# Reordered start-up: adapter selection split by half, id load and pool loads resequenced, second-half input split and down-LoRA preparation moved

A Trainium2 kernel in raw Bass, reviewed for correctness before it was run.

## The reference

~~~python
import numpy as np
import jax
import jax.numpy as jnp
def _softmax(x, axis=-1):
    return jax.nn.softmax(x, axis=axis)
def _gelu(x):
    return jax.nn.gelu(x, approximate=True)
def _silu(x):
    return jax.nn.silu(x)
def _sigmoid(x):
    return jax.nn.sigmoid(x)
def _layernorm(x, axis=-1, eps=1e-05):
    m = jnp.mean(x, axis=axis, keepdims=True)
    v = jnp.var(x, axis=axis, keepdims=True)
    return (x - m) / jnp.sqrt(v + eps)
def _scatter_add(tgt, idx, src, axis=0):
    return tgt.at[idx].add(src)
def _segment_sum(src, seg, n):
    return jax.ops.segment_sum(src, seg, n)
kernel_name = 'mk_adaln_ffn_d2_seqx_r8_45d0e5'
def setup_inputs(seed: int=0):
    np.random.seed(seed)
    _w = jnp.asarray
    def _rec_inputs():
        import jax
        import jax.numpy as jnp
        _rk = jax.random.key(seed)
        x = 7.22e-05 + 1 * jax.random.normal(jax.random.fold_in(_rk, 1), (8, 128, 512), jnp.float32)
        _lenS = 128 - jax.random.randint(jax.random.fold_in(_rk, 7), (8,), 0, max(1, 128 // 4) + 1, jnp.int32)
        _lenS2 = 128 - jax.random.randint(jax.random.fold_in(_rk, 8), (8,), 0, max(1, 128 // 4) + 1, jnp.int32)
        itok_B_2_6 = jax.random.randint(jax.random.fold_in(_rk, 11), (8,), 2, 7, jnp.int32)
        itok_B_0_7 = jax.random.randint(jax.random.fold_in(_rk, 12), (8,), 0, 8, jnp.int32)
        return (x, itok_B_2_6, itok_B_0_7)
    x, itok_B_2_6, itok_B_0_7 = _rec_inputs()
    def _L0_cond_setup():
        import jax, jax.numpy as jnp
        import numpy as np
        B, N, H, F = (4, 64, 512, 1376)
        L, R, RANK = (1, 16, 16)
        SCALE = 0.5
        key = jax.random.key(seed)
        ks = jax.random.split(key, 12)
        nrm = lambda k, shape, fan: jax.random.normal(k, shape, jnp.float32) * fan ** (-0.5)
        inp = {'x': jax.random.normal(ks[0], (B, N, H), jnp.float32), 'W_gate': nrm(ks[1], (F, H), H), 'W_up': nrm(ks[2], (F, H), H), 'W_down': nrm(ks[3], (H, F), F), 'A_gate': nrm(ks[4], (L, R, RANK, H), H), 'B_gate': nrm(ks[5], (L, R, F, RANK), RANK), 'A_up': nrm(ks[6], (L, R, RANK, H), H), 'B_up': nrm(ks[7], (L, R, F, RANK), RANK), 'A_down': nrm(ks[8], (L, R, RANK, F), F), 'B_down': nrm(ks[9], (L, R, H, RANK), RANK), 'lora_indices': jax.random.randint(ks[10], (B,), 0, R), 'layer_idx': 0}
        return inp
    _L0_cond_all = _L0_cond_setup()
    _L0_cond_in = {k: v for k, v in _L0_cond_all.items() if k in ('W_gate', 'W_up', 'W_down', 'A_gate', 'B_gate', 'A_up', 'B_up', 'A_down', 'B_down')}
    del _L0_cond_all
    def _L0_ffn_setup():
        import jax, jax.numpy as jnp
        import numpy as np
        BLOCK_SIZE = 64
        OUT_F, IN_F = (512, 512)
        def dequantize(qweights, scales, block_size=BLOCK_SIZE):
            shape = qweights.shape
            n = qweights.size
            flat = qweights.reshape(-1)
            pad = -n % block_size
            if pad:
                flat = jnp.pad(flat, (0, pad))
            blocks = flat.reshape(-1, block_size).astype(scales.dtype) * scales
            return blocks.reshape(-1)[:n].reshape(shape)
        key = jax.random.key(seed)
        k_x, k_w, k_s, k_b = jax.random.split(key, 4)
        x = jax.random.normal(k_x, (4, 256, 512), dtype=jnp.float32)
        quantized_weights = jax.random.randint(k_w, (OUT_F, IN_F), -128, 128, dtype=jnp.int32).astype(jnp.int8)
        n_blocks = (OUT_F * IN_F + BLOCK_SIZE - 1) // BLOCK_SIZE
        scale_values = jax.random.uniform(k_s, (n_blocks, 1), minval=0.001, maxval=0.02, dtype=jnp.float32)
        bias = jax.random.normal(k_b, (OUT_F,), dtype=jnp.float32) * 0.02
        return {'x': x, 'quantized_weights': quantized_weights, 'scale_values': scale_values, 'bias': bias}
    _L0_ffn_all = _L0_ffn_setup()
    _L0_ffn_in = {k: v for k, v in _L0_ffn_all.items() if k in ('quantized_weights', 'scale_values', 'bias')}
    del _L0_ffn_all
    def _L1_cond_setup():
        import jax, jax.numpy as jnp
        import numpy as np
        TOP_K = 2
        LANG_BIAS = 5.0
        SCALING = 32.0 / 16.0
        LANGUAGE_PAD_ID = -1
        key = jax.random.key(seed)
        ks = jax.random.split(key, 6)
        B, T, D, O, E, R = (4, 256, 512, 512, 8, 16)
        x = jax.random.normal(ks[0], (B, T, D), dtype=jnp.float32)
        language_ids = jax.random.randint(ks[1], (B,), 0, E).astype(jnp.int64)
        W = jax.random.normal(ks[2], (O, D), dtype=jnp.float32) * (1.0 / np.sqrt(D))
        Wr = jax.random.normal(ks[3], (E, D), dtype=jnp.float32) * (1.0 / np.sqrt(D))
        A = jax.random.normal(ks[4], (E, R, D), dtype=jnp.float32) * (1.0 / np.sqrt(D))
        Bm = jax.random.normal(ks[5], (O, R), dtype=jnp.float32) * 0.0
        Bm = jnp.broadcast_to(Bm, (E, O, R)) + jax.random.normal(ks[5], (E, O, R), dtype=jnp.float32) * 0.02
        return {'x': x, 'language_ids': language_ids, 'W': W, 'Wr': Wr, 'A': A, 'B': Bm}
    _L1_cond_all = _L1_cond_setup()
    _L1_cond_in = {k: v for k, v in _L1_cond_all.items() if k in ('W', 'Wr', 'A', 'B')}
    del _L1_cond_all
    def _L1_ffn_setup():
        import jax, jax.numpy as jnp
        import numpy as np
        NUM_EXPERTS = 8
        TOP_K = 2
        RANK = 16
        LORA_ALPHA = 32
        SCALING = LORA_ALPHA / RANK
        key = jax.random.key(seed)
        ks = jax.random.split(key, 6)
        B, S, D_IN, D_OUT = (4, 256, 512, 512)
        x = jax.random.normal(ks[0], (B, S, D_IN), dtype=jnp.float32)
        W_base = jax.random.normal(ks[1], (D_OUT, D_IN), dtype=jnp.float32) * 0.02
        b_base = jax.random.normal(ks[2], (D_OUT,), dtype=jnp.float32) * 0.02
        W_router = jax.random.normal(ks[3], (NUM_EXPERTS, D_IN), dtype=jnp.float32) * 0.02
        A = jax.random.normal(ks[4], (NUM_EXPERTS, RANK, D_IN), dtype=jnp.float32) * 0.02
        Bm = jax.random.normal(ks[5], (D_OUT, RANK), dtype=jnp.float32) * 0.02
        Bm = jnp.broadcast_to(Bm, (NUM_EXPERTS, D_OUT, RANK)) * jnp.arange(1, NUM_EXPERTS + 1, dtype=jnp.float32)[:, None, None] * 0.2
        return {'x': x, 'W_base': W_base, 'b_base': b_base, 'W_router': W_router, 'A': A, 'B': Bm}
    _L1_ffn_all = _L1_ffn_setup()
    _L1_ffn_in = {k: v for k, v in _L1_ffn_all.items() if k in ('W_base', 'b_base', 'W_router', 'A', 'B')}
    del _L1_ffn_all
    return {'x': x, 'itok_B_2_6': itok_B_2_6, 'itok_B_0_7': itok_B_0_7, 'L0_cond_W_gate': _L0_cond_in['W_gate'], 'L0_cond_W_up': _L0_cond_in['W_up'], 'L0_cond_W_down': _L0_cond_in['W_down'], 'L0_cond_A_gate': _L0_cond_in['A_gate'], 'L0_cond_B_gate': _L0_cond_in['B_gate'], 'L0_cond_A_up': _L0_cond_in['A_up'], 'L0_cond_B_up': _L0_cond_in['B_up'], 'L0_cond_A_down': _L0_cond_in['A_down'], 'L0_cond_B_down': _L0_cond_in['B_down'], 'L0_ffn_quantized_weights': _L0_ffn_in['quantized_weights'], 'L0_ffn_scale_values': _L0_ffn_in['scale_values'], 'L0_ffn_bias': _L0_ffn_in['bias'], 'L1_cond_W': _L1_cond_in['W'], 'L1_cond_Wr': _L1_cond_in['Wr'], 'L1_cond_A': _L1_cond_in['A'], 'L1_cond_B': _L1_cond_in['B'], 'L1_ffn_W_base': _L1_ffn_in['W_base'], 'L1_ffn_b_base': _L1_ffn_in['b_base'], 'L1_ffn_W_router': _L1_ffn_in['W_router'], 'L1_ffn_A': _L1_ffn_in['A'], 'L1_ffn_B': _L1_ffn_in['B']}
def reference(x, itok_B_2_6, itok_B_0_7, L0_cond_W_gate, L0_cond_W_up, L0_cond_W_down, L0_cond_A_gate, L0_cond_B_gate, L0_cond_A_up, L0_cond_B_up, L0_cond_A_down, L0_cond_B_down, L0_ffn_quantized_weights, L0_ffn_scale_values, L0_ffn_bias, L1_cond_W, L1_cond_Wr, L1_cond_A, L1_cond_B, L1_ffn_W_base, L1_ffn_b_base, L1_ffn_W_router, L1_ffn_A, L1_ffn_B):
    import jax
    import jax.numpy as jnp
    def _L0_cond_ref(x, W_gate, W_up, W_down, A_gate, B_gate, A_up, B_up, A_down, B_down, lora_indices, layer_idx):
        import jax, jax.numpy as jnp
        import numpy as np
        B, N, H, F = (4, 64, 512, 1376)
        L, R, RANK = (1, 16, 16)
        SCALE = 0.5
        def lora_add(base, inp, A, B):
            Ab = A[layer_idx][lora_indices]
            Bb = B[layer_idx][lora_indices]
            t = jnp.einsum('bri,bni->bnr', Ab, inp)
            return base + jnp.einsum('bor,bnr->bno', Bb, t) * SCALE
        gate = lora_add(jnp.einsum('bnh,fh->bnf', x, W_gate), x, A_gate, B_gate)
        up = lora_add(jnp.einsum('bnh,fh->bnf', x, W_up), x, A_up, B_up)
        act = jax.nn.silu(gate) * up
        down = lora_add(jnp.einsum('bnf,hf->bnh', act, W_down), act, A_down, B_down)
        return down
    def _L0_ffn_ref(x, quantized_weights, scale_values, bias):
        import jax, jax.numpy as jnp
        import numpy as np
        BLOCK_SIZE = 64
        OUT_F, IN_F = (512, 512)
        def dequantize(qweights, scales, block_size=BLOCK_SIZE):
            shape = qweights.shape
            n = qweights.size
            flat = qweights.reshape(-1)
            pad = -n % block_size
            if pad:
                flat = jnp.pad(flat, (0, pad))
            blocks = flat.reshape(-1, block_size).astype(scales.dtype) * scales
            return blocks.reshape(-1)[:n].reshape(shape)
        w_fp = dequantize(quantized_weights, scale_values)
        return jnp.einsum('bsi,oi->bso', x, w_fp) + bias
    def _L1_cond_ref(x, language_ids, W, Wr, A, B):
        import jax, jax.numpy as jnp
        import numpy as np
        TOP_K = 2
        LANG_BIAS = 5.0
        SCALING = 32.0 / 16.0
        LANGUAGE_PAD_ID = -1
        base = jnp.einsum('btd,od->bto', x, W)
        E = Wr.shape[0]
        logits = jnp.einsum('btd,ed->bte', x.astype(jnp.float32), Wr.astype(jnp.float32))
        expert_targets = language_ids
        valid = expert_targets >= 0
        tgt = jnp.where(valid, expert_targets, 0)
        bias = jax.nn.one_hot(tgt, E, dtype=logits.dtype) * LANG_BIAS
        bias = jnp.where(valid[:, None], bias, 0.0)
        logits = logits + bias[:, None, :]
        topw, topi = jax.lax.top_k(logits, TOP_K)
        weights = jax.nn.softmax(topw, axis=-1)
        gates = jnp.sum(jax.nn.one_hot(topi, E, dtype=weights.dtype) * weights[..., None], axis=-2)
        gates = gates.astype(x.dtype)
        h = jnp.einsum('btd,erd->bter', x, A)
        lora_out = jnp.einsum('bter,bte,eor->bto', h, gates, B)
        return base + SCALING * lora_out
    def _L1_ffn_ref(x, W_base, b_base, W_router, A, B):
        import jax, jax.numpy as jnp
        import numpy as np
        NUM_EXPERTS = 8
        TOP_K = 2
        RANK = 16
        LORA_ALPHA = 32
        SCALING = LORA_ALPHA / RANK
        bs, seq, d_in = x.shape
        T = bs * seq
        xf = x.reshape(T, d_in)
        base = xf @ W_base.T + b_base
        logits = xf @ W_router.T
        rw, sel = jax.lax.top_k(logits, TOP_K)
        rw = jax.nn.softmax(rw, axis=-1)
        onehot = jax.nn.one_hot(sel, NUM_EXPERTS, dtype=rw.dtype)
        w = jnp.einsum('tk,tke->te', rw, onehot)
        h = jnp.einsum('td,erd->ter', xf, A)
        lora = jnp.einsum('ter,te,eor->to', h, w, B) * SCALING
        return (base + lora).reshape(bs, seq, -1)
    x = x + _L0_ffn_ref(_L0_cond_ref(x, L0_cond_W_gate, L0_cond_W_up, L0_cond_W_down, L0_cond_A_gate, L0_cond_B_gate, L0_cond_A_up, L0_cond_B_up, L0_cond_A_down, L0_cond_B_down, itok_B_2_6, 0), L0_ffn_quantized_weights, L0_ffn_scale_values, L0_ffn_bias)
    x = x + _L1_ffn_ref(_L1_cond_ref(x, itok_B_0_7, L1_cond_W, L1_cond_Wr, L1_cond_A, L1_cond_B), L1_ffn_W_base, L1_ffn_b_base, L1_ffn_W_router, L1_ffn_A, L1_ffn_B)
    return x
_drawn_inputs = setup_inputs
def setup_inputs(seed=0):
    import zlib
    import numpy as np
    out = dict(_drawn_inputs(seed))
    spreads = {}
    factors = {'L0_ffn_bias': 43.351, 'L1_ffn_b_base': 64.0}
    for name, (base, spread) in spreads.items():
        noise = np.random.default_rng([zlib.crc32(name.encode()), seed]).standard_normal(out[name].shape)
        drawn = base * np.exp(spread * noise) if base else spread * noise
        out[name] = jnp.asarray(drawn.astype(out[name].dtype))
    for name, factor in factors.items():
        out[name] = (out[name] * factor).astype(out[name].dtype)
    return out
~~~

## The kernel before

This version passed the check below.

Parts that the change does not touch are left out, as marked.

~~~python
from contextlib import ExitStack
import concourse.bass as bass
from concourse import mybir
F32 = mybir.dt.float32
F32R = mybir.dt.float32r
I32 = mybir.dt.int32
I8 = mybir.dt.int8
U32 = mybir.dt.uint32
ALU = mybir.AluOpType
ACT = mybir.ActivationFunctionType
P = 128
B = 8
D = 512
KD = D // P
HALVES = 2
HS = B // HALVES
TOK = HS * P
F = 1376
FC = -(-F // P)
RANK = 16
ADAPTERS = 16
E = 8
PAIR = 2 * RANK
GU = 2 * KD * P
AG = 2 * KD * RANK
LW = KD * D + KD * P + D
LORA_SCALE = 0.5
LANG_BIAS = 5.0
STEPS = HALVES * FC
LOOPED = 4
RC = PAIR + E
C_PAIR, C_DOWN, C_ID, C_IOTA, C_BIAS = 0, 256, 768, 896, 904
CONSTS = 912
def build(nc, x, ids, consts, a_sel, b_gu, b_dn, w_ffn, q_w, q_scale, routers, l1_w, out):
    with ExitStack() as ctx:
        def sem(name):
            return ctx.enter_context(nc.semaphore(name))
        def sb(name, shape, dt=F32, where=ctx):
            return where.enter_context(nc.sbuf_tensor(name, shape, dt))
        ids_sb = sb("ids_sb", [1, 8], I32)
        lang_i = sb("lang_i", [P, B], I32)
        lang_f = sb("lang_f", [P, B])
        cst = sb("cst", [P, CONSTS])
        XF = sb("XF", [P, KD, HALVES * TOK])
        PH = sb("PH", [P, KD, HALVES * TOK], F32R)
        PL = sb("PL", [P, KD, HALVES * TOK], F32R)
# ... lines 47 to 50 left out
        QH = sb("QH", [P, KD, D], F32R)
        QL = sb("QL", [P, KD, D], F32R)
        rt_raw = sb("rt_raw", [P, 2, KD, E])
        RT = sb("RT", [P, 2, KD, RC], F32R)
# ... lines 55 to 60 left out
        early = ctx.enter_context(ExitStack())
        w_raw = [sb(f"w_raw{i}", [P, GU + D], where=early) for i in range(2)]
        GUH = [sb(f"GUH{i}", [P, 2, KD, P], F32R, early) for i in range(2)]
        GUL = [sb(f"GUL{i}", [P, 2, KD, P], F32R, early) for i in range(2)]
        WDH = [sb(f"WDH{i}", [P, D], F32R, early) for i in range(2)]
        WDL = [sb(f"WDL{i}", [P, D], F32R, early) for i in range(2)]
        b_raw = [sb(f"b_raw{i}", [PAIR, 2, 2 * P], where=early) for i in range(2)]
        BGU = [sb(f"BGU{i}", [3 * PAIR, 2, 2 * P], F32R, early) for i in range(2)]
        sel_raw = sb("sel_raw", [P, B, AG + FC * RANK], where=early)
        a_raw = sel_raw[:, :, 0:AG].rearrange("p b (k r) -> p b k r", r=RANK)
        ad_raw = sel_raw[:, :, AG:].rearrange("p b (c r) -> p b c r", r=RANK)
        ADN = [sb(f"ADN{i}", [P, 2, HS * RANK], F32R, early) for i in range(2)]
        bd_raw = sb("bd_raw", [HS * RANK, HALVES, D], where=early)
        BD1 = sb("BD1", [P, HALVES, D], F32R, early)
        BD2 = sb("BD2", [P, HALVES, D], F32R, early)
        AH = sb("AH", [P, HALVES, 2 * KD, HS, RANK], F32R, early)
        AL = sb("AL", [P, HALVES, 2 * KD, HS, RANK], F32R, early)
        TM = sb("TM", [P, TOK], where=early)
        TH = sb("TH", [P, TOK], F32R, early)
        TL = sb("TL", [P, TOK], F32R, early)
        RGU = sb("RGU", [3 * PAIR, HALVES, 2, 2, 2 * P], F32R, early)
        TDM = sb("TDM", [P, TOK], where=early)
        TD1 = sb("TD1", [P, TOK], F32R, early)
        TD2 = sb("TD2", [P, TOK], F32R, early)
        sil = [sb(f"sil{i}", [P, TOK], where=early) for i in range(2)]
        act_f = [sb(f"act_f{i}", [P, TOK], where=early) for i in range(2)]
        ACH = [sb(f"ACH{i}", [P, TOK], F32R, early) for i in range(2)]
        ACL = [sb(f"ACL{i}", [P, TOK], F32R, early) for i in range(2)]
        early.close()
        UH = sb("UH", [P, KD, HALVES * TOK], F32R)
        UL = sb("UL", [P, KD, HALVES * TOK], F32R)
        LH = [sb(f"LH{i}", [P, LW], F32R) for i in range(2)]
        LL = [sb(f"LL{i}", [P, LW], F32R) for i in range(2)]
        hid = sb("hid", [P, TOK])
        gh = sb("gh", [P, TOK])
        GHH = sb("GHH", [P, TOK], F32R)
        GHL = sb("GHL", [P, TOK], F32R)
        route_t = sb("route_t", [RC, TOK])
        part_l = sb("part_l", [P, HS, E])
        logit = sb("logit", [P, HS, E])
        top8 = sb("top8", [P, HS, E])
        top8_i = sb("top8_i", [P, HS, E], U32)
        top2_f = sb("top2_f", [P, HS, 2])
        gap = sb("gap", [P, HS, 1])
        gap_e = sb("gap_e", [P, HS, 1])
        half_sum = sb("half_sum", [P, HS, 1])
        gate2 = sb("gate2", [P, HS, 2])
        onehot = sb("onehot", [P, HS, 2, E])
        chosen = sb("chosen", [P, HS, 2, E])
        gates = sb("gates", [P, HS, E])
        gates_r = sb("gates_r", [P, HS, E, RANK])
        PB = [ctx.enter_context(nc.psum_tensor(f"bank{i}", [P, TOK], F32)) for i in range(8)]
        GATE, UP, TDN, TGU = PB[4], PB[5], PB[6], PB[7]
        ROUTE, HID, GATET, LOGITS = PB[4:8]
        ids_in, x_in, cst_in, lang_in = sem("ids_in"), [sem(f"x_in{k}") for k in range(KD + 1)], sem("cst_in"), sem("lang_in")
        a_in, bd_in, q_in, rt_in, gu0_in = sem("a_in"), sem("bd_in"), sem("q_in"), sem("rt_in"), sem("gu0_in")
        w_in, b_in = [sem("w_in0"), sem("w_in1")], [sem("b_in0"), sem("b_in1")]
        first_w_in = [sem("first_w_in0"), sem("first_w_in1")]
        l1_in = [sem("l1_in0"), sem("l1_in1")]
        x_hi, x_split = sem("x_hi"), sem("x_split")
        a_hi, a_split = sem("a_hi"), sem("a_split")
        gu0_hi, gu0_split, warm_zero = sem("gu0_hi"), sem("gu0_split"), sem("warm_zero")
        gu_hi, gu_split, b_hi, b_split = sem("gu_hi"), sem("gu_split"), sem("b_hi"), sem("b_split")
        dn_hi, dn_split = sem("dn_hi"), sem("dn_split")
        bd_hi, bd_split = sem("bd_hi"), sem("bd_split")
        t_done, t_masked, t_hi, t_rest, r_hi, r_rest = (sem(n) for n in ("t_done", "t_masked", "t_hi", "t_rest", "r_hi", "r_rest"))
        gu_done, silu_done, act_done, act_hi, act_split = (sem(n) for n in ("gu_done", "silu_done", "act_done", "act_hi", "act_split"))
        dn_done, td_done, td_masked, td_hi, td_split, td_shift = (sem(n) for n in ("dn_done", "td_done", "td_masked", "td_hi", "td_split", "td_shift"))
        d_done, d_hi, d_split = sem("d_done"), sem("d_hi"), sem("d_split")
        q_prod, q_hi, q_split, rt_zero, rt_hi, rt_split = (sem(n) for n in ("q_prod", "q_hi", "q_split", "rt_zero", "rt_hi", "rt_split"))
        f_done, x2_done, u_hi, u_split = (sem(n) for n in ("f_done", "x2_done", "u_hi", "u_split"))
        l1_hi, l1_split = sem("l1_hi"), sem("l1_split")
        route_done, route_copied, logits_done, gap_done, exp_done, gates_done = (sem(n) for n in ("route_done", "route_copied", "logits_done", "gap_done", "exp_done", "gates_done"))
        hid_done, hid_copied, gatet_done, gh_done, gh_hi, gh_split = (sem(n) for n in ("hid_done", "hid_copied", "gatet_done", "gh_done", "gh_hi", "gh_split"))
        o_done, y_hi, y_split, x3_done, stored = (sem(n) for n in ("o_done", "y_hi", "y_split", "x3_done", "stored"))
        chain = sem("chain")
        def half(h):
            return slice(h * TOK, (h + 1) * TOK)
        def f32(ap):
            return ap.bitcast(F32)
        def gate_bank(s):
            return PB[0] if isinstance(s, int) and s == 1 else GATE
        def up_bank(s):
            return PB[1] if isinstance(s, int) and s == 1 else UP
        def dyn(i):
            return bass.DynSlice(i, 1)
        def steps(eng, h, step, first=2, turns=LOOPED):
            with eng.Fori(0, turns) as i:
                for j in range(2):
                    k = h * FC + first + j
                    step(i * 2 + (first + j), i * 2 + k, k % 2, i + k // 2)
        def one_step(h, c, step):
            s = h * FC + c
            step(c, s, s % 2, s // 2)
        block = ctx.enter_context(nc.Block())
        @block.sync
        def _(sp):
            sp.dma_start(w_raw[0][:, 0:GU], w_ffn[0, :, 0:GU]).then_inc(gu0_in, 16)
            for k in range(KD):
                sp.dma_start(XF[:, k, half(0)], x[0, :, k, :]).then_inc(x_in[k], 16)
            sp.wait_ge(ids_in, 16)
            who = [sp.value_load(ids_sb[0:1, b:b + 1], min_val=0, max_val=ADAPTERS - 1) for b in range(B)]
            for b in range(B):
                sp.dma_start(sel_raw[:, b:b + 1, :], a_sel[dyn(who[b])].rearrange("a p n -> p a n")).then_inc(a_in, 16)
            def load_b(c, par, h):
                for i in range(HS):
                    sp.dma_start(b_raw[par][RANK * (i % 2):RANK * (i % 2) + RANK, i // 2, :],
                                 b_gu[dyn(who[h * HS + i]), c].rearrange("a c r n -> r (a c n)")).then_inc(b_in[par], 16)
            load_b(slice(0, 1), 0, 0)
            load_b(slice(1, 2), 1, 0)
            for b in range(B):
                sp.dma_start(bd_raw[RANK * (b % HS):RANK * (b % HS) + RANK, b // HS, :],
                             b_dn[dyn(who[b])].rearrange("a r n -> r (a n)")).then_inc(bd_in, 16)
            def load(h):
                def step(c, s, par, turn):
                    sp.wait_ge(dn_split, s - 1)
                    sp.dma_start(w_raw[par][:, :], w_ffn[dyn(c)].rearrange("a p n -> p (a n)")).then_inc(w_in[par], 16)
                    sp.wait_ge(b_split, s - 1)
                    load_b(dyn(c), par, h)
                return step
            steps(sp, 0, load(0))
            one_step(0, FC - 1, load(0))
            sp.dma_start(q_i32[:, :, :], q_w[:, :, :]).then_inc(q_in, 16)
            sp.dma_start(q_sc[:, :, :], q_scale[:, :, :]).then_inc(q_in, 16)
            sp.dma_start(rt_raw[:, :, :, :], routers[:, :, :, :]).then_inc(rt_in, 16)
            sp.dma_start(l1_raw[:, :], l1_w[0]).then_inc(l1_in[0], 16)
            steps(sp, 1, load(1), first=0, turns=LOOPED + 1)
            one_step(1, FC - 1, load(1))
            sp.wait_ge(l1_split, 4)
            sp.dma_start(l1_raw[:, :], l1_w[1]).then_inc(l1_in[1], 16)
            for h in range(HALVES):
                for o in range(KD):
                    sp.wait_ge(x3_done, h * KD + o + 1)
                    sp.dma_start(out[h, :, o, :], XF[:, o, half(h)]).then_inc(stored, 16)
            sp.wait_ge(stored, 16 * HALVES * KD)
        @block.gpsimd
        def _(pool):
            nc.gpsimd.memset(warm[:, :], 0.0).then_inc(warm_zero, 1)
            nc.gpsimd.memset(f32(RT[:, :, :, :]), 0.0).then_inc(rt_zero, 1)
            pool.wait_ge(x_in[KD - 1], 16)
            pool.dma_start(cst[:, :], consts[:, :]).then_inc(cst_in, 16)
            pool.dma_start(w_raw[0][:, GU:GU + D], w_ffn[0, :, GU:GU + D]).then_inc(first_w_in[0], 16)
            pool.dma_start(w_raw[1][:, :], w_ffn[1]).then_inc(first_w_in[1], 16)
            pool.dma_start(XF[:, :, half(1)], x[1]).then_inc(x_in[KD], 16)
            pool.dma_start(lang_i[:, :], ids[1:2, :].partition_broadcast(P)).then_inc(lang_in, 16)
        @block.scalar
        def _(act):
            def high(dst, src):
                return nc.scalar.activation(dst, src, ACT.Copy)
            act.dma_start(ids_sb[:, :], ids[0:1, :]).then_inc(ids_in, 16)
            act.wait_ge(warm_zero, 1)
            nc.scalar.activation(warm[:, :], warm[:, :], ACT.Silu)
            def split_x(h, ks=range(KD)):
                for k in ks:
                    act.wait_ge(x_in[KD if h else k], 16)
                    high(PH[:, k, half(h)], XF[:, k, half(h)]).then_inc(x_hi, 1)
            def split_gu(par):
                high(GUH[par][:, :, :, :].rearrange("p g k m -> p (g k m)"), w_raw[par][:, 0:GU]).then_inc(gu_hi, 1)
            def split_b(s, par, turn):
                act.wait_ge(b_in[par], (turn + 1) * 16 * HS)
                high(BGU[par][0:PAIR, :, :], b_raw[par][:, :, :])
                high(BGU[par][PAIR:2 * PAIR, :, :], b_raw[par][:, :, :]).then_inc(b_hi, 1)
            def rhs_gu(h):
                act.wait_ge(t_masked, h + 1)
                if h:
                    act.wait_ge(r_hi, h)
                high(TH[:, :], TM[:, :]).then_inc(t_hi, 1)
                act.wait_ge(t_rest, h + 1)
                for g in range(2):
                    for p in range(2):
                        q = PAIR * (2 * g + p)
                        last = high(RGU[PAIR:2 * PAIR, h, p, g, :], f32(TL[q:q + PAIR, 2 * P * p:2 * P * p + 2 * P]))
                last.then_inc(r_rest, 1)
            def weights_in(s, par, turn):
                if isinstance(s, int) and s < 2:
                    act.wait_ge(first_w_in[par], 16)
                else:
                    act.wait_ge(w_in[par], turn * 16)
            def split_down(h, c, s, par, turn):
                if not isinstance(s, int) or s >= 2:
                    act.wait_ge(dn_done, s - 1)
                weights_in(s, par, turn)
                cs = slice(c, c + 1) if isinstance(c, int) else dyn(c)
                high(ADN[par][:, 0, :].rearrange("p (b r) -> p b r", r=RANK),
                     ad_raw[:, h * HS:(h + 1) * HS, cs, :].rearrange("p b c r -> p b (c r)"))
                high(WDH[par][:, :], w_raw[par][:, GU:GU + D]).then_inc(dn_hi, 1)
            def step_for(h):
                def step(c, s, par, turn, more=True):
                    if not isinstance(s, int) or s > 0:
                        split_down(h, c, s, par, turn)
                    if more:
                        nxt, nturn = 1 - par, turn + par
                        weights_in(s + 1, nxt, nturn)
                        if not isinstance(s, int) or s >= 1:
                            act.wait_ge(gu_done, s)
                        split_gu(nxt)
                        split_b(s + 1, nxt, nturn)
                    act.wait_ge(gu_done, s + 1)
                    nc.scalar.activation(sil[par][:, :], gate_bank(s)[:, :], ACT.Silu).then_inc(silu_done, 1)
                    act.wait_ge(act_done, s + 1)
                    high(ACH[par][:, :], act_f[par][:, :]).then_inc(act_hi, 1)
                return step
            def down_rhs(h):
                act.wait_ge(td_masked, h + 1)
                high(TD1[:, :], TDM[:, :]).then_inc(td_hi, 1)
                high(TD2[64:128, :], TDM[0:64, :]).then_inc(td_shift, 1)
            def cond_out(h):
                for o in range(KD):
                    act.wait_ge(d_done, h * KD + o + 1)
                    high(PH[:, o, half(h)], PB[o][:, :]).then_inc(d_hi, 1)
            def split_q(ks):
                for k in ks:
                    act.wait_ge(q_prod, k + 1)
                    high(QH[:, k, :], q_f[:, :]).then_inc(q_hi, 1)
            act.wait_ge(gu0_in, 16)
            high(GUH[0][:, 0], w_raw[0][:, 0:GU // 2].rearrange("p (k m) -> p k m", k=KD)).then_inc(gu0_hi, 1)
            split_x(0, range(0, 1))
            high(GUH[0][:, 1], w_raw[0][:, GU // 2:GU].rearrange("p (k m) -> p k m", k=KD)).then_inc(gu0_hi, 1)
            split_x(0, range(1, KD))
            act.wait_ge(a_in, 16 * B)
            for h in range(HALVES):
                high(AH[:, h].rearrange("p k b r -> p b k r"), a_raw[:, h * HS:(h + 1) * HS]).then_inc(a_hi, 1)
            weights_in(1, 1, 0)
            split_gu(1)
            split_b(0, 0, 0)
            split_b(1, 1, 0)
            one_step(0, 0, lambda *a: split_down(0, *a))
            rhs_gu(0)
            split_x(1)
            one_step(0, 0, lambda *a: step_for(0)(*a, more=False))
            act.wait_ge(bd_in, 16 * B)
            high(BD1[0:64, :, :], bd_raw[:, :, :])
            high(BD1[64:128, :, :], bd_raw[:, :, :])
            high(BD2[0:64, :, :], bd_raw[:, :, :]).then_inc(bd_hi, 1)
            one_step(0, 1, step_for(0))
            rhs_gu(1)
            steps(act, 0, step_for(0))
            one_step(0, FC - 1, step_for(0))
            down_rhs(0)
            one_step(1, 0, step_for(1))
            cond_out(0)
            one_step(1, 1, step_for(1))
            act.wait_ge(rt_in, 16)
            act.wait_ge(rt_zero, 1)
            for i in range(2):
                high(RT[:, i, :, 0:E], rt_raw[:, i, :, :]).then_inc(rt_hi, 1)
            split_q(range(0, 2))
            steps(act, 1, step_for(1))
            split_q(range(2, KD))
            one_step(1, FC - 1, lambda *a: step_for(1)(*a, more=False))
            down_rhs(1)
            def split_l1(i, q):
                n = LW // 4
                if q == 0:
                    act.wait_ge(l1_in[i], 16)
                high(LH[i][:, q * n:(q + 1) * n], l1_raw[:, q * n:(q + 1) * n]).then_inc(l1_hi, 1)
            def split_x2(t):
                h, o = divmod(t, KD)
                act.wait_ge(x2_done, t + 1)
                high(UH[:, o, half(h)], XF[:, o, half(h)]).then_inc(u_hi, 1)
            split_x2(0)
            split_x2(1)
            cond_out(1)
            for t in range(2, HALVES * KD):
                split_x2(t)
                if t < 6:
                    split_l1(0, t - 2)
            for i in range(2):
                for h in range(HALVES):
                    n = 2 * i + h
                    act.wait_ge(route_done, n + 1)
# ... lines 332 to 341 left out
                    act.wait_ge(gh_done, n + 1)
                    high(GHH[:, :], gh[:, :]).then_inc(gh_hi, 1)
                    if n == 0:
                        split_l1(1, 2)
                        split_l1(1, 3)
                    for o in range(KD):
                        if i == 0:
                            act.wait_ge(o_done, n * KD + o + 1)
                            high(PH[:, o, half(h)], PB[o][:, :]).then_inc(y_hi, 1)
        @block.vector
        def _(dve):
            count = [0]
            def link(ins):
                count[0] += 1
                ins.then_inc(chain, 1)
                dve.wait_ge(chain, count[0])
            def rest(dst, src, hi):
                return nc.vector.tensor_tensor(dst, src, f32(hi), ALU.subtract)
            def split_x(h, ks=range(KD)):
                for k in ks:
                    dve.wait_ge(x_hi, h * KD + k + 1)
                    rest(PL[:, k, half(h)], XF[:, k, half(h)], PH[:, k, half(h)]).then_inc(x_split, 1)
            def split_b(s, par):
                dve.wait_ge(b_hi, s + 1)
                rest(BGU[par][2 * PAIR:3 * PAIR, :, :], b_raw[par][:, :, :], BGU[par][0:PAIR, :, :]).then_inc(b_split, 1)
            def rhs_gu(h):
                dve.wait_ge(t_done, h + 1)
# ... lines 369 to 374 left out
                if h:
                    dve.wait_ge(r_rest, h)
                rest(TL[:, :], TM[:, :], TH[:, :]).then_inc(t_rest, 1)
                for g in range(2):
                    for p in range(2):
# ... lines 380 to 384 left out
            def split_gu(s, par):
                dve.wait_ge(gu_hi, s)
                rest(GUL[par][:, :, :, :].rearrange("p g k m -> p (g k m)"), w_raw[par][:, 0:GU],
                     GUH[par][:, :, :, :].rearrange("p g k m -> p (g k m)")).then_inc(gu_split, 1)
            def split_down(h, c, s, par):
                dve.wait_ge(dn_hi, s + 1)
                cs = slice(c, c + 1) if isinstance(c, int) else dyn(c)
                rest(ADN[par][:, 1, :].rearrange("p (b r) -> p b r", r=RANK),
                     ad_raw[:, h * HS:(h + 1) * HS, cs, :].rearrange("p b c r -> p b (c r)"),
                     ADN[par][:, 0, :].rearrange("p (b r) -> p b r", r=RANK))
                rest(WDL[par][:, :], w_raw[par][:, GU:GU + D], WDH[par][:, :]).then_inc(dn_split, 1)
            def step_for(h):
                def step(c, s, par, turn, more=True):
                    if not isinstance(s, int) or s > 0:
                        split_down(h, c, s, par)
                    if more:
                        split_gu(s + 1, 1 - par)
                        split_b(s + 1, 1 - par)
                    dve.wait_ge(silu_done, s + 1)
                    nc.vector.tensor_tensor(act_f[par][:, :], sil[par][:, :], up_bank(s)[:, :], ALU.mult).then_inc(act_done, 1)
                    dve.wait_ge(act_hi, s + 1)
                    rest(ACL[par][:, :], act_f[par][:, :], ACH[par][:, :]).then_inc(act_split, 1)
                return step
            def down_rhs(h):
                dve.wait_ge(td_done, h + 1)
                nc.vector.tensor_tensor(TDM[:, :], TDN[:, :], down_mask, ALU.mult).then_inc(td_masked, 1)
                dve.wait_ge(td_hi, h + 1)
                rest(TD2[0:64, :], TDM[0:64, :], TD1[0:64, :]).then_inc(td_split, 1)
            def cond_out(h):
                for o in range(KD):
                    dve.wait_ge(d_hi, h * KD + o + 1)
                    rest(PL[:, o, half(h)], PB[o][:, :], PH[:, o, half(h)]).then_inc(d_split, 1)
            def split_q(ks):
                for k in ks:
                    if k:
                        dve.wait_ge(q_split, k)
                    else:
                        dve.wait_ge(q_in, 32)
                    nc.vector.tensor_tensor(q_f[:, :], q_i32[:, k, :].bitcast(I8), q_sc[:, k, :], ALU.mult).then_inc(q_prod, 1)
                    dve.wait_ge(q_hi, k + 1)
                    rest(QL[:, k, :], q_f[:, :], QH[:, k, :]).then_inc(q_split, 1)
            def split_gu0(g):
                dve.wait_ge(gu0_hi, g + 1)
                rest(GUL[0][:, g], w_raw[0][:, g * GU // 2:(g + 1) * GU // 2].rearrange("p (k m) -> p k m", k=KD), GUH[0][:, g]).then_inc(gu0_split, 1)
            split_gu0(0)
            split_x(0, range(0, 1))
            split_gu0(1)
            split_x(0, range(1, KD))
            for h in range(HALVES):
                dve.wait_ge(a_hi, h + 1)
                rest(AL[:, h].rearrange("p k b r -> p b k r"), a_raw[:, h * HS:(h + 1) * HS],
                     AH[:, h].rearrange("p k b r -> p b k r")).then_inc(a_split, 1)
            split_gu(1, 1)
            split_b(0, 0)
            split_b(1, 1)
            split_down(0, 0, 0, 0)
            dve.wait_ge(cst_in, 16)
            rhs_gu(0)
            split_x(1)
            one_step(0, 0, lambda *a: step_for(0)(*a, more=False))
            dve.wait_ge(bd_hi, 1)
            rest(BD2[64:128, :, :], bd_raw[:, :, :], BD1[0:64, :, :]).then_inc(bd_split, 1)
            one_step(0, 1, step_for(0))
            rhs_gu(1)
            steps(dve, 0, step_for(0))
            one_step(0, FC - 1, step_for(0))
            down_rhs(0)
            one_step(1, 0, step_for(1))
            cond_out(0)
            one_step(1, 1, step_for(1))
            for i in range(2):
                dve.wait_ge(rt_hi, i + 1)
                rest(RT[:, i, :, PAIR:RC], rt_raw[:, i, :, :], RT[:, i, :, 0:E]).then_inc(rt_split, 1)
            split_q(range(0, 2))
            dve.wait_ge(lang_in, 16)
            link(nc.vector.tensor_copy(lang_f[:, :], lang_i[:, :]))
            link(nc.vector.tensor_tensor(lang_bias[:, :, :], iota_e.unsqueeze(1).to_broadcast([P, B, E]),
                                         lang_f[:, :].unsqueeze(2).to_broadcast([P, B, E]), ALU.is_equal))
            link(nc.vector.tensor_scalar(lang_bias[:, :, :], lang_bias[:, :, :], LANG_BIAS, None, ALU.mult))
            steps(dve, 1, step_for(1))
            split_q(range(2, KD))
            one_step(1, FC - 1, lambda *a: step_for(1)(*a, more=False))
            down_rhs(1)
            def split_l1(i, q):
                n = LW // 4
                dve.wait_ge(l1_hi, 4 * i + q + 1)
                rest(LL[i][:, q * n:(q + 1) * n], l1_raw[:, q * n:(q + 1) * n], LH[i][:, q * n:(q + 1) * n]).then_inc(l1_split, 1)
            def x2_tile(t):
                h, o = divmod(t, KD)
                dve.wait_ge(f_done, t + 1)
                nc.vector.scalar_tensor_tensor(XF[:, o, half(h)], PB[o if h else o + 4][:, :], cst[:, C_BIAS + o:C_BIAS + o + 1],
                                               XF[:, o, half(h)], ALU.add, ALU.add).then_inc(x2_done, 1)
                dve.wait_ge(u_hi, t + 1)
                rest(UL[:, o, half(h)], XF[:, o, half(h)], UH[:, o, half(h)]).then_inc(u_split, 1)
            x2_tile(0)
            x2_tile(1)
            cond_out(1)
            for t in range(2, HALVES * KD):
                x2_tile(t)
                if t < 6:
                    split_l1(0, t - 2)
            for i in range(2):
                for h in range(HALVES):
                    n = 2 * i + h
                    dve.wait_ge(logits_done, n + 1)
# ... lines 490 to 515 left out
                    dve.wait_ge(gh_hi, n + 1)
                    rest(GHL[:, :], gh[:, :], GHH[:, :]).then_inc(gh_split, 1)
                    if n == 0:
                        for q in range(4):
                            split_l1(1, q)
                    for o in range(KD):
                        if i == 0:
                            dve.wait_ge(y_hi, n * KD + o + 1)
                            rest(PL[:, o, half(h)], PB[o][:, :], PH[:, o, half(h)]).then_inc(y_split, 1)
                        else:
                            dve.wait_ge(o_done, n * KD + o + 1)
# ... lines 527 to 529 left out
        def _(pe):
# ... lines 531 to 534 left out
            def t_gu(h):
# ... lines 536 to 539 left out
                for k in range(KD):
                    cols = [t[:, h].rearrange("p k b r -> p k (b r)")[:, 2 * k:2 * k + 2, :] for t in (AH, AL)]
                    last = product(TGU[:, :], cols[0].rearrange("p g m -> p (g m)"), cols[1].rearrange("p g m -> p (g m)"),
                                   PH[:, k, half(h)], PL[:, k, half(h)], k == 0, k == KD - 1)
# ... lines 544 to 582 left out
            def down_main(h):
                def step(c, s, par, turn):
                    first = isinstance(c, int) and c == 0
                    for o in range(KD):
                        if first and h:
                            pe.wait_ge(d_split, o + 1)
                        elif first and o < 2:
                            pe.wait_ge((silu_done, act_done)[o], 2)
                        m = slice(o * P, (o + 1) * P)
                        last = product(PB[o][:, :], WDH[par][:, m], WDL[par][:, m], ACH[par][:, :], ACL[par][:, :], first, False)
                    last.then_inc(dn_done, 1)
                return step
            def down_lora(h):
                pe.wait_ge(bd_split, 1)
                pe.wait_ge(td_split, h + 1)
                pe.wait_ge(td_shift, h + 1)
                for o in range(KD):
                    m = slice(o * P, (o + 1) * P)
                    nc.tensor.matmul(PB[o][:, :], BD1[:, h, m], TD1[:, :], start=False, stop=False)
                    nc.tensor.matmul(PB[o][:, :], BD2[:, h, m], TD2[:, :], start=False, stop=True).then_inc(d_done, 1)
            def gate_up(h):
                def step(*a):
# ... lines 605 to 617 left out
            def ffn(t):
                h, o = divmod(t, KD)
                if o == 0:
                    pe.wait_ge(q_split, KD)
                    pe.wait_ge(d_split, (h + 1) * KD)
                m = slice(o * P, (o + 1) * P)
                for k in range(KD):
                    last = product(PB[o if h else o + 4][:, :], QH[:, k, m], QL[:, k, m], PH[:, k, half(h)], PL[:, k, half(h)], k == 0, k == KD - 1)
# ... lines 626 to 632 left out
            t_gu(0)
            one_step(0, 1, gate_up_main(0))
            one_step(0, 0, gate_up_lora(0))
            one_step(0, 1, gate_up_lora(0))
            t_gu(1)
            one_step(0, 0, down(0))
            steps(pe, 0, both(0))
            one_step(0, FC - 1, both(0))
            one_step(0, FC - 1, down_a(0))
            one_step(1, 0, gate_up(1))
            one_step(0, FC - 1, down_main(0))
            down_lora(0)
            one_step(1, 1, both(1))
            steps(pe, 1, both(1))
            one_step(1, FC - 1, both(1))
            one_step(1, FC - 1, down_a(1))
            one_step(1, FC - 1, down_main(1))
            ffn(0)
            ffn(1)
            down_lora(1)
            for t in range(2, HALVES * KD):
                if t == 2:
                    pe.wait_ge(td_masked, 2)
# ... lines 656 to 658 left out
            for i in range(2):
                WH, WL = (t[:, 0:KD * D].rearrange("p (k n) -> p k n", k=KD) for t in (LH[i], LL[i]))
                AHI, ALO = (t[:, KD * D:KD * D + KD * P].rearrange("p (k n) -> p k n", k=KD) for t in (LH[i], LL[i]))
                BHI, BLO = (t[:, KD * D + KD * P:LW] for t in (LH[i], LL[i]))
                SH, SL = ((UH, UL), (PH, PL))[i]
                for h in range(HALVES):
                    n = 2 * i + h
                    pe.wait_ge((u_split, y_split)[i], (h + 1) * KD)
# ... lines 667 to 682 left out
                    for o in range(KD):
                        m = slice(o * P, (o + 1) * P)
                        if n == 0:
                            pe.wait_ge(x2_done, KD + o + 1)
# ... lines 687 to 700 left out
                    for o in range(KD):
                        m = slice(o * P, (o + 1) * P)
                        product(PB[o][:, :], BHI[:, m], BLO[:, m], GHH[:, :], GHL[:, :], False, True).then_inc(o_done, 1)
def _const_table(np):
# ... lines 705 to 711 left out
def kernel(**inputs):
# ... lines 713 to 718 left out
    def padded(w, axis):
        pad = [(0, 0)] * w.ndim
        pad[axis] = (0, FC * P - F)
        return np.pad(w, pad)
    x = a["x"].reshape(HALVES, TOK, KD, P).transpose(0, 3, 2, 1)
    consts = _const_table(np)
    consts[:, C_BIAS:C_BIAS + KD] = a["L0_ffn_bias"].reshape(KD, P).T
    consts[:, C_BIAS + KD:C_BIAS + 2 * KD] = a["L1_ffn_b_base"].reshape(KD, P).T
    gu = [padded(a[f"L0_cond_W_{n}"], 0).reshape(FC, P, KD, P).transpose(0, 3, 2, 1) for n in ("gate", "up")]
    down = padded(a["L0_cond_W_down"], 1).T.reshape(FC, P, D)
    w_ffn = np.concatenate([np.stack(gu, 2).reshape(FC, P, GU), down], 2)
    a_gu = np.stack([a[f"L0_cond_A_{n}"][0].reshape(ADAPTERS, RANK, KD, P) for n in ("gate", "up")], 3)
    a_gu = a_gu.transpose(0, 4, 2, 3, 1).reshape(ADAPTERS, P, 2 * KD, RANK)
    b_gu = np.stack([padded(a[f"L0_cond_B_{n}"][0], 1).reshape(ADAPTERS, FC, P, RANK) for n in ("gate", "up")], 3)
    b_gu = b_gu.transpose(0, 1, 4, 3, 2).reshape(ADAPTERS, FC, RANK, 2 * P)
    a_dn = padded(a["L0_cond_A_down"][0], 2).reshape(ADAPTERS, RANK, FC, P).transpose(0, 3, 2, 1)
    a_sel = np.concatenate([a_gu.reshape(ADAPTERS, P, AG), a_dn.reshape(ADAPTERS, P, FC * RANK)], 2)
    b_dn = a["L0_cond_B_down"][0].transpose(0, 2, 1)
    q_w = np.ascontiguousarray(tiles(a["L0_ffn_quantized_weights"])).view(np.int32)
# ... lines 738 to 740 left out
    l1_w = np.stack([np.concatenate([tiles(a[w]).reshape(P, -1), tiles(a[la].reshape(E * RANK, D)).reshape(P, -1),
                                     a[lb].transpose(0, 2, 1).reshape(P, D)], 1)
                     for w, la, lb in (("L1_cond_W", "L1_cond_A", "L1_cond_B"), ("L1_ffn_W_base", "L1_ffn_A", "L1_ffn_B"))])
    ids = np.stack([a["itok_B_2_6"], a["itok_B_0_7"]])
    nc = _bacc.Bacc("TRN2", target_bir_lowering=False, num_devices=1)
    arrays, args = {}, []
    for name, v in (("x", x), ("ids", ids), ("consts", consts), ("a_sel", a_sel), ("b_gu", b_gu), ("b_dn", b_dn),
                    ("w_ffn", w_ffn), ("q_w", q_w), ("q_scale", q_scale), ("routers", routers), ("l1_w", l1_w)):
        v = np.ascontiguousarray(v)
        arrays[f"in_{name}"] = v
        args.append(nc.dram_tensor(f"in_{name}", v.shape, mybir.dt.from_np(v.dtype), kind="ExternalInput").ap())
    args.append(nc.dram_tensor("out_t", (HALVES, P, KD, TOK), F32, kind="ExternalOutput").ap())
# ... lines 753 to 757 left out
~~~

## The change

The change shortens the time before the first matmuls. The id load moves to the head of the sync queue, and the adapter A matrices are loaded and split per half under two semaphores, so half 0 need not wait for half 1's selection. The second weight tile is requested ahead of the constants. The split of the second half's `x` fills ScalarE's wait for `t_rest`, and the down-projection LoRA operands are prepared after the looped steps, nearer to their use.

~~~diff
--- before.py
+++ after.py
@@ -112,9 +112,9 @@
         PB = [ctx.enter_context(nc.psum_tensor(f"bank{i}", [P, TOK], F32)) for i in range(8)]
         GATE, UP, TDN, TGU = PB[4], PB[5], PB[6], PB[7]
         ROUTE, HID, GATET, LOGITS = PB[4:8]
         ids_in, x_in, cst_in, lang_in = sem("ids_in"), [sem(f"x_in{k}") for k in range(KD + 1)], sem("cst_in"), sem("lang_in")
-        a_in, bd_in, q_in, rt_in, gu0_in = sem("a_in"), sem("bd_in"), sem("q_in"), sem("rt_in"), sem("gu0_in")
+        a_in, bd_in, q_in, rt_in, gu0_in = [sem("a_in0"), sem("a_in1")], sem("bd_in"), sem("q_in"), sem("rt_in"), sem("gu0_in")
         w_in, b_in = [sem("w_in0"), sem("w_in1")], [sem("b_in0"), sem("b_in1")]
         first_w_in = [sem("first_w_in0"), sem("first_w_in1")]
         l1_in = [sem("l1_in0"), sem("l1_in1")]
         x_hi, x_split = sem("x_hi"), sem("x_split")
@@ -154,21 +154,27 @@
             step(c, s, s % 2, s // 2)
         block = ctx.enter_context(nc.Block())
         @block.sync
         def _(sp):
+            sp.dma_start(ids_sb[:, :], ids[0:1, :]).then_inc(ids_in, 16)
             sp.dma_start(w_raw[0][:, 0:GU], w_ffn[0, :, 0:GU]).then_inc(gu0_in, 16)
             for k in range(KD):
                 sp.dma_start(XF[:, k, half(0)], x[0, :, k, :]).then_inc(x_in[k], 16)
             sp.wait_ge(ids_in, 16)
-            who = [sp.value_load(ids_sb[0:1, b:b + 1], min_val=0, max_val=ADAPTERS - 1) for b in range(B)]
-            for b in range(B):
-                sp.dma_start(sel_raw[:, b:b + 1, :], a_sel[dyn(who[b])].rearrange("a p n -> p a n")).then_inc(a_in, 16)
+            who = {}
             def load_b(c, par, h):
                 for i in range(HS):
                     sp.dma_start(b_raw[par][RANK * (i % 2):RANK * (i % 2) + RANK, i // 2, :],
                                  b_gu[dyn(who[h * HS + i]), c].rearrange("a c r n -> r (a c n)")).then_inc(b_in[par], 16)
-            load_b(slice(0, 1), 0, 0)
-            load_b(slice(1, 2), 1, 0)
+            for h in range(HALVES):
+                mine = range(h * HS, (h + 1) * HS)
+                for b in mine:
+                    who[b] = sp.value_load(ids_sb[0:1, b:b + 1], min_val=0, max_val=ADAPTERS - 1)
+                for b in mine:
+                    sp.dma_start(sel_raw[:, b:b + 1, :], a_sel[dyn(who[b])].rearrange("a p n -> p a n")).then_inc(a_in[h], 16)
+                if h == 0:
+                    load_b(slice(0, 1), 0, 0)
+                    load_b(slice(1, 2), 1, 0)
             for b in range(B):
                 sp.dma_start(bd_raw[RANK * (b % HS):RANK * (b % HS) + RANK, b // HS, :],
                              b_dn[dyn(who[b])].rearrange("a r n -> r (a n)")).then_inc(bd_in, 16)
             def load(h):
@@ -197,24 +203,26 @@
         def _(pool):
             nc.gpsimd.memset(warm[:, :], 0.0).then_inc(warm_zero, 1)
             nc.gpsimd.memset(f32(RT[:, :, :, :]), 0.0).then_inc(rt_zero, 1)
             pool.wait_ge(x_in[KD - 1], 16)
+            pool.dma_start(w_raw[1][:, :], w_ffn[1]).then_inc(first_w_in[1], 16)
             pool.dma_start(cst[:, :], consts[:, :]).then_inc(cst_in, 16)
             pool.dma_start(w_raw[0][:, GU:GU + D], w_ffn[0, :, GU:GU + D]).then_inc(first_w_in[0], 16)
-            pool.dma_start(w_raw[1][:, :], w_ffn[1]).then_inc(first_w_in[1], 16)
             pool.dma_start(XF[:, :, half(1)], x[1]).then_inc(x_in[KD], 16)
             pool.dma_start(lang_i[:, :], ids[1:2, :].partition_broadcast(P)).then_inc(lang_in, 16)
         @block.scalar
         def _(act):
             def high(dst, src):
                 return nc.scalar.activation(dst, src, ACT.Copy)
-            act.dma_start(ids_sb[:, :], ids[0:1, :]).then_inc(ids_in, 16)
             act.wait_ge(warm_zero, 1)
             nc.scalar.activation(warm[:, :], warm[:, :], ACT.Silu)
             def split_x(h, ks=range(KD)):
                 for k in ks:
                     act.wait_ge(x_in[KD if h else k], 16)
                     high(PH[:, k, half(h)], XF[:, k, half(h)]).then_inc(x_hi, 1)
+            def split_a(h):
+                act.wait_ge(a_in[h], 16 * HS)
+                high(AH[:, h].rearrange("p k b r -> p b k r"), a_raw[:, h * HS:(h + 1) * HS]).then_inc(a_hi, 1)
             def split_gu(par):
                 high(GUH[par][:, :, :, :].rearrange("p g k m -> p (g k m)"), w_raw[par][:, 0:GU]).then_inc(gu_hi, 1)
             def split_b(s, par, turn):
                 act.wait_ge(b_in[par], (turn + 1) * 16 * HS)
@@ -224,8 +232,10 @@
                 act.wait_ge(t_masked, h + 1)
                 if h:
                     act.wait_ge(r_hi, h)
                 high(TH[:, :], TM[:, :]).then_inc(t_hi, 1)
+                if h == 0:
+                    split_x(1)
                 act.wait_ge(t_rest, h + 1)
                 for g in range(2):
                     for p in range(2):
                         q = PAIR * (2 * g + p)
@@ -276,26 +286,24 @@
             high(GUH[0][:, 0], w_raw[0][:, 0:GU // 2].rearrange("p (k m) -> p k m", k=KD)).then_inc(gu0_hi, 1)
             split_x(0, range(0, 1))
             high(GUH[0][:, 1], w_raw[0][:, GU // 2:GU].rearrange("p (k m) -> p k m", k=KD)).then_inc(gu0_hi, 1)
             split_x(0, range(1, KD))
-            act.wait_ge(a_in, 16 * B)
-            for h in range(HALVES):
-                high(AH[:, h].rearrange("p k b r -> p b k r"), a_raw[:, h * HS:(h + 1) * HS]).then_inc(a_hi, 1)
+            split_a(0)
             weights_in(1, 1, 0)
             split_gu(1)
             split_b(0, 0, 0)
             split_b(1, 1, 0)
             one_step(0, 0, lambda *a: split_down(0, *a))
+            split_a(1)
             rhs_gu(0)
-            split_x(1)
             one_step(0, 0, lambda *a: step_for(0)(*a, more=False))
+            one_step(0, 1, step_for(0))
+            rhs_gu(1)
+            steps(act, 0, step_for(0))
             act.wait_ge(bd_in, 16 * B)
             high(BD1[0:64, :, :], bd_raw[:, :, :])
             high(BD1[64:128, :, :], bd_raw[:, :, :])
             high(BD2[0:64, :, :], bd_raw[:, :, :]).then_inc(bd_hi, 1)
-            one_step(0, 1, step_for(0))
-            rhs_gu(1)
-            steps(act, 0, step_for(0))
             one_step(0, FC - 1, step_for(0))
             down_rhs(0)
             one_step(1, 0, step_for(1))
             cond_out(0)
@@ -429,25 +437,27 @@
             split_gu0(0)
             split_x(0, range(0, 1))
             split_gu0(1)
             split_x(0, range(1, KD))
-            for h in range(HALVES):
+            def split_a(h):
                 dve.wait_ge(a_hi, h + 1)
                 rest(AL[:, h].rearrange("p k b r -> p b k r"), a_raw[:, h * HS:(h + 1) * HS],
                      AH[:, h].rearrange("p k b r -> p b k r")).then_inc(a_split, 1)
+            split_a(0)
             split_gu(1, 1)
             split_b(0, 0)
             split_b(1, 1)
             split_down(0, 0, 0, 0)
+            split_a(1)
             dve.wait_ge(cst_in, 16)
             rhs_gu(0)
             split_x(1)
             one_step(0, 0, lambda *a: step_for(0)(*a, more=False))
-            dve.wait_ge(bd_hi, 1)
-            rest(BD2[64:128, :, :], bd_raw[:, :, :], BD1[0:64, :, :]).then_inc(bd_split, 1)
             one_step(0, 1, step_for(0))
             rhs_gu(1)
             steps(dve, 0, step_for(0))
+            dve.wait_ge(bd_hi, 1)
+            rest(BD2[64:128, :, :], bd_raw[:, :, :], BD1[0:64, :, :]).then_inc(bd_split, 1)
             one_step(0, FC - 1, step_for(0))
             down_rhs(0)
             one_step(1, 0, step_for(1))
             cond_out(0)
~~~

## The check

The check is the build for the chip, then a run in the instruction-level simulator with its race detector on. The run must end, and the outputs must be finite and agree with the reference within bounds. The ways it can end:

A. it passes
B. a data race: two accesses to the same memory (SBUF, PSUM or DRAM) that nothing orders, a PSUM bank conflict among them
C. a semaphore race: a wait that different increments can meet, or an increment or clear that is not ordered with a wait and can change what the wait sees
D. deadlock or hang: instructions wait on each other for ever, whether the build finds the cycle, the simulator stops, or the run times out
E. NaN or inf turns up in an output or on the way
F. wrong values: finite, but they differ from the reference by more than the check allows
G. a read of memory that was never written or still holds another tile's data, or an access out of bounds
H. the build refuses the kernel: no space, an operand or instruction that the hardware rules do not allow, or a check of the builder such as low-precision accumulation
I. the chip stops the program with an error

## The review, before the run

**Adapter selection (`a_in[h]`).** Each half receives HS = 4 DMAs of 16, so `act.wait_ge(a_in[h], 16 * HS)` waits for 64, the full total. No partial count can meet it, which respects the Trainium skill's DMA page (only the full completion count shows that data landed).
- ScalarE now reads `a_raw[:, 0:4]` while DMAs still write `sel_raw[:, 4:8]`. The `b` dimension is outermost in the free axis, so the byte ranges are disjoint.
- The first `split_down` reads `ad_raw[:, 0:4, 0]`, covered by `a_in[0]`. All half-1 reads of `ad_raw` come after `split_a(1)` in ScalarE's program.
- VectorE reads the same bytes only after `a_hi` or `dn_hi`, both raised by ScalarE after its own wait.

**AH/AL.** Act writes `AH[:, 1]` while PE may read `AH[:, 0]`. These are separate slices of the HALVES dimension. PE's wait in `t_gu` is not shown, but either threshold on `a_split` (1 or 2 for half 0) is reached before anything needs `t_done`. Even without its own wait, `t_gu(1)` needs the second half's `x_split`, which VectorE raises after `split_a(1)`.

**Order of increments against waits at start-up.**
- ScalarE raises `a_hi`=1, `gu_hi`=1, `b_hi`=1,2, `dn_hi`=1, `a_hi`=2.
- VectorE waits in the same order: `split_a(0)`, `split_gu(1, 1)`, `split_b` twice, `split_down`, `split_a(1)`.
- No cycle arises, and none of these steps depends on PE.

**`split_x(1)` inside `rhs_gu(0)`.** This place deserves the least trust, because it removes an implied edge. Formerly `x_hi` of 5 or more also meant that ScalarE had finished reading `TL` and writing `RGU` for half 0.
- The next `TL` write has its own guard: `if h: dve.wait_ge(r_rest, h)`.
- `TM` is guarded by `t_hi`, and `TH` by `act.wait_ge(r_hi, h)`.
- PE uses `RGU` in step 0's `gate_up_lora`, which runs before `t_gu(1)`. It therefore could not have leaned on the second half's `x_split` in the passing version.
- Liveness: `split_x(1)` waits on `x_in[KD]`, raised by a pool DMA that depends only on `x_in[KD - 1]`. VectorE's `TL` subtraction needs only `t_hi`, raised before the inserted code. `x_hi` still counts 1..4 and then 5..8.

**BD1/BD2 moved after the loop.** Both engines moved the block to the same point, after c = 2..9 and before c = 10.
- `bd_in` reaches 128 from eight DMAs issued before sync's loop.
- VectorE waits for `bd_hi` only after its loop, and act reaches that write after its own.
- PE's only consumer, `down_lora`, waits for `bd_split`, and `down_lora(0)` comes after step 10's main product. All 128 partitions of both tensors are still written.
- The lost edge only implied that act's step 0 was finished, which VectorE already knows from `act_hi`.

**Sync queue.** `ids_sb` is written by the first DMA and read by `value_load` after `sp.wait_ge(ids_in, 16)`.
- `who` holds 0..3 before the first `load_b(…, 0)` calls, and all eight before the `bd_raw` loads and the half-1 loads. The final number of live registers is unchanged.
- `b_in[par]` still gets 64 per turn, and reloads remain behind `b_split`.

**Pool queue.** The three reordered DMAs have separate semaphores and destinations. `w_raw[1]` and the tail of `w_raw[0]` are awaited through `first_w_in[par]`, and the constants through `cst_in`.

**Reuse of `early` space.** UH, UL, LH and LL overlay the early tensors, but are first written after `down_rhs(1)` or later. Everything moved stays within half 0, so every moved early read still comes before the late writes. Every DMA into `sel_raw` is still awaited by act.

**Resources, PSUM and numerics.** One semaphore is added to fewer than 90, below the 256 on the core in the Trainium skill's overview, of which some are reserved. No shape, dtype, partition start or bank use changes. The arithmetic and its order within each accumulator are the same, so values should match the passing version.

Chances: A 91, B 3, C 1, D 2, E 0.5, F 1, G 0.5, H 1, I 0.

Forecast: A

## The result

The version passed the check.

## Why

The version passed. The places below carry the most risk.

**Selection by half.** Each half issues HS = 4 DMAs with `.then_inc(a_in[h], 16)`. ScalarE waits `act.wait_ge(a_in[h], 16 * HS)`, which is 64, all that semaphore ever receives. Leaving the wait at `16 * B` = 128 on the split semaphore would have hung ScalarE. Keeping one shared semaphore with a wait of 64 would have let half 1's increments meet half 0's wait.

While ScalarE reads `a_raw[:, 0:4]`, DMAs may still write `sel_raw[:, 4:8]`. These are different bytes, because the adapter index is the outer free dimension. The early `split_down` reads only `ad_raw` entries 0..3, which `a_in[0]` covers. Half 1's `ad_raw` reads follow `split_a(1)` in ScalarE's program, and VectorE reads them behind `dn_hi`.

**Start-up order on two engines.** ScalarE raises `a_hi` 1, `gu_hi` 1, `b_hi` 1 and 2, `dn_hi` 1, then `a_hi` 2. VectorE waits in that same order. Another place for `split_a(1)` on VectorE behind `split_a(0)` within this stretch would at most have made VectorE wait longer, since ScalarE waits on none of VectorE's results in this stretch.

**`split_x(1)` inside `rhs_gu(0)`.** It sits after the write of `TH` has raised `t_hi` and before `act.wait_ge(t_rest, h + 1)`. Its only wait is `x_in[KD]`, which a pool DMA raises without help from ScalarE, so the wait cannot close a cycle.

The move does drop an edge: the second half's `x_hi` no longer implies that ScalarE has read `TL` and written `RGU`. The next `TL` write has its own guard, `dve.wait_ge(r_rest, h)`. PE runs `gate_up_lora(0)` for steps 0 and 1 before `t_gu(1)`, so its first reads of half 0's `RGU` could not rest on a wait that `t_gu(1)` makes for the second half's `x_split`.

**`BD1` and `BD2` moved behind the loop.** `LOOPED` is 4, so `steps` covers c = 2..9. FC is 11, so the block now sits before c = 10 on both engines. `down_lora(0)` waits `pe.wait_ge(bd_split, 1)` and comes after step 10's `down_main`.

The dangerous slip was to move ScalarE's half only. VectorE's wait for `bd_hi` would then stand before `one_step(0, 1, ...)`. ScalarE's `act.wait_ge(act_done, s + 1)` in that step would stand before its `bd_hi` increment. VectorE would wait for `bd_hi` and ScalarE for `act_done`, for ever (not run).

**Ids and weight indices.** `sp.wait_ge(ids_in, 16)` precedes the first `value_load`. `who` holds entries 0..3 before the two `load_b(..., 0)` calls and all eight before the `bd_raw` loads.

**Pool queue.** The three reordered DMAs have separate destinations. Their semaphores, `first_w_in[1]`, `cst_in` and `first_w_in[0]`, count separately, so their order carries no meaning for correctness.

No arithmetic operation or order within an accumulator changed, which fits the agreement with the reference.

**What the evidence does not settle.** PE's waits at the head of `t_gu` and in `gate_up_lora` are left out above, so the argument there rests on program order and on the pass. No timing is shown, so whether the first matmuls start sooner is open.

## On a chip

The simulator pass does not show how the DMAs interleave on a chip, nor whether the new order saves any time. The split waits use full counts (64 of 64 per half), which the Trainium skill's page "DMA: Bandwidth & Descriptors" gives as the only value that means all data landed. No run on a chip is shown.

## The review in hindsight

The forecast was right. Two steps decided it: lining up ScalarE's increments (`a_hi` 1, `gu_hi`, `b_hi`, `dn_hi`, `a_hi` 2) against VectorE's waits, and asking what the move of `split_x(1)` stopped implying.

For the second, the review looked for another guard on each buffer instead of trusting the move. It named `r_rest` for `TL`, `t_hi` for `TM` and `r_hi` for `TH`. For `RGU` it used PE's program order, where step 0's `gate_up_lora` precedes `t_gu(1)`. That closed the place it had marked as least trusted as far as the printed lines allow: VectorE's wait on `t_hi`, its increment of `r_hi` and PE's wait for `RGU` are not printed.

It also checked that the `BD1` and `BD2` block moved to the same point on both engines, which is the move that would have hung had only ScalarE's half been made. It counted both halves of the selection to 64. No real flaw shows in its argument.

## What to carry to other kernels

When work moves within one engine's program, list the increments it raises and the waits on the other engine, and check that both sides still meet in an order with no cycle. Then list what the old position implied for free, and find an explicit wait that still gives it, directly or through program order behind that wait; program order alone does not make it safe for one instruction to read what the one before it on the same engine wrote. When one semaphore is split into several, recount each total against its wait, since for a DMA only the full count means the data has landed.
